# A change to a kernel

A Trainium2 kernel in raw Bass for eight cores. Each change is traced through the code before it is run; then its result is given, and at the end why.

## The inputs

From the reference program:

~~~python
kernel_name = 'mk_seq_postln_d1_jaxref_1024_0634b2'
def setup_inputs(seed: int = 0):
    np.random.seed(seed)
    _w = jnp.asarray
    def _L0_attn_setup():
        import jax, jax.numpy as jnp
        import numpy as np
        B, S, E, H, D = (2, 2048, 1024, 16, 64)
        key = jax.random.key(seed)
        ks = jax.random.split(key, 9)
        sc = 0.02
        return {'x': jax.random.normal(ks[0], (B, S, E), dtype=jnp.float32), 'Wq': jax.random.normal(ks[1], (H, E, D), dtype=jnp.float32) * sc, 'bq': jax.random.normal(ks[2], (H, D), dtype=jnp.float32) * sc, 'Wk': jax.random.normal(ks[3], (H, E, D), dtype=jnp.float32) * sc, 'bk': jax.random.normal(ks[4], (H, D), dtype=jnp.float32) * sc, 'Wv': jax.random.normal(ks[5], (H, E, D), dtype=jnp.float32) * sc, 'bv': jax.random.normal(ks[6], (H, D), dtype=jnp.float32) * sc, 'Wo': jax.random.normal(ks[7], (E, E), dtype=jnp.float32) * sc, 'bo': jax.random.normal(ks[8], (E,), dtype=jnp.float32) * sc}
    _L0_attn_in = _L0_attn_setup()
    def _L0_ffn_setup():
        import jax, jax.numpy as jnp
        import numpy as np
        DIM = 1024
        HIDDEN = 3072
        SCALE = 1.0 / 127.0
        def _dequant(w_int, dtype):
            return w_int.astype(dtype) * jnp.asarray(SCALE, dtype)
        key = jax.random.key(seed)
        k_x, k_g, k_u, k_d = jax.random.split(key, 4)
        x = jax.random.normal(k_x, (4, 2048, DIM), dtype=jnp.float32)
        w_gate = jax.random.randint(k_g, (HIDDEN, DIM), -127, 128, dtype=jnp.int32)
        w_up = jax.random.randint(k_u, (HIDDEN, DIM), -127, 128, dtype=jnp.int32)
        w_down = jax.random.randint(k_d, (DIM, HIDDEN), -127, 128, dtype=jnp.int32)
        return {'x': x, 'w_gate': w_gate, 'w_up': w_up, 'w_down': w_down}
    _L0_ffn_in = _L0_ffn_setup()
    _d = {
        "L0_attn_x": _L0_attn_in["x"],
        "L0_attn_Wq": _L0_attn_in["Wq"],
        "L0_attn_bq": _L0_attn_in["bq"],
        "L0_attn_Wk": _L0_attn_in["Wk"],
        "L0_attn_bk": _L0_attn_in["bk"],
        "L0_attn_Wv": _L0_attn_in["Wv"],
        "L0_attn_bv": _L0_attn_in["bv"],
        "L0_attn_Wo": _L0_attn_in["Wo"],
        "L0_attn_bo": _L0_attn_in["bo"],
        "L0_ffn_w_gate": _L0_ffn_in["w_gate"],
        "L0_ffn_w_up": _L0_ffn_in["w_up"],
        "L0_ffn_w_down": _L0_ffn_in["w_down"],
    }
    _x0 = _d["L0_attn_x"]
    _d["L0_attn_x"] = jax.random.normal(jax.random.fold_in(jax.random.key(seed), 1), (4, 4096, 1024), dtype=_x0.dtype)
    del _x0
    return _d
~~~

## The kernel

This version passes the check below. Parts that the changes do not touch are left out, as marked.

~~~python
import numpy as np
import ml_dtypes
from contextlib import ExitStack
import concourse.bass as bass
import concourse.mybir as mybir
from concourse.bass_utils import run_bass_kernel_spmd
F32 = mybir.dt.float32
BF16 = mybir.dt.bfloat16
I32 = mybir.dt.int32
AF = mybir.ActivationFunctionType
ALU = mybir.AluOpType
SEQ, EMB, NHEAD, DHEAD, HID = 4096, 1024, 16, 64, 3072
NPAIR, NEC, NHC = 8, 8, 24
NQ = 2048
NTC = SEQ // 128
SCALE = 0.125
FS2 = 1.0 / (127.0 * 127.0)
EPS = 1e-5
NSLOT = 7
LAG = 3
GAP = 1.5
NY2 = 4
SBUF0 = 16512
KB = 1024
class Plan:
    def __init__(self):
        self.tiles = []
        self.blocks = []
        self.block_tiles = []
        self.units = []
        self.unit_no = {}
        self.row_units = []
        self.pe = []
        self.act = []
        self.dve = []
        self.masked = {}
# ... lines 37 to 52 left out
    def _first_units(self):
        for i in range(8):
            self._unit('K', 0, i)
            self._unit('V', 0, 2 * i)
            self._unit('V', 0, 2 * i + 1)
            if i % 2:
                self._unit('Q', 0, i // 2)
            if 1 <= i <= 4:
                self._unit('V', 1, i - 1)
    def _attention(self):
        slots = self._slots()
        n = len(self.tiles)
        steps = []
        for k, (first, last) in enumerate(slots):
            steps += [(first + (last - first) * e / 8, k, e) for e in range(8)]
        norms, parts = {}, []
        for g in range(n + LAG):
            b4 = g - LAG
            if b4 >= 0 and b4 < n - LAG:
                self.pe.append(('PV', (b4, b4 % 2)))
            if g < n:
                self.pe.append(('S', g))
                self.act.append(('X', g))
                for qt in norms.pop(g - 2, ()):
                    self.act.append(('R', qt))
                    norms.setdefault(-g - 1, []).append(qt)
                self._steps(steps, g + 0.5, norms, g)
                if g - 1 in self.masked:
                    self.dve.append(('M', g - 1))
                if parts:
                    self.dve.append(('B', parts.pop(0)))
                for qt in norms.pop(-g, ()):
                    self.dve.append(('N', qt))
                if b4 >= 0:
                    if b4 < n - LAG:
                        self.pe.append(('PV', (b4, 1 - b4 % 2)))
                    self._block_end(b4, parts)
                self._steps(steps, g + 1, norms, g)
        self.dve.append(('M', n - 1))
        self._steps(steps, 2 * n, norms, n - 1)
        for some in norms.values():
            self.act.extend(('R', qt) for qt in some if ('R', qt) not in self.act)
            self.dve.extend(('N', qt) for qt in some)
        for qt in range(4):
            self._unit('T', qt)
        for g in range(n - LAG, n):
            self.pe.append(('PV', (g, g % 2)))
            self._unit('T', 4 + g - (n - LAG))
            self.pe.append(('PV', (g, 1 - g % 2)))
            self._block_end(g, parts)
        self._unit('T', 7)
    def _block_end(self, g, parts):
        p, t, _, _, _ = self.tiles[g]
        b = 4 * p + t
        if g == self.block_tiles[b][-1]:
            self.dve.append(('D', b))
            parts.extend((b, i) for i in range(4))
            if b == len(self.blocks) - 1:
                self.dve.extend(('B', x) for x in parts)
    def _steps(self, steps, now, norms, g):
        while steps and steps[0][0] < now:
            _, k, e = steps.pop(0)
            self.pe.append(('R', (k, e)))
            if e == 7 and k:
                no = self.row_units[k - 1]
                self.dve.append(('E', no))
                if self.units[no][0] == 'W' and self.units[no][2] == 1:
                    norms.setdefault(g, []).append(self.units[no][1])
    def _slots(self):
        def kq(p):
            return [('K', p, 0), ('K', p, 1), ('Q', p, 0), ('K', p, 2), ('K', p, 3), ('Q', p, 1),
                    ('K', p, 4), ('K', p, 5), ('Q', p, 2), ('K', p, 6), ('K', p, 7), ('Q', p, 3)]
        def v(g, first, last):
            return [('V', g, i) for i in range(first, last)]
        beside = [(0, 68, kq(1) + v(1, 4, 10)), (68, 136, v(1, 10, 16) + kq(2)),
                  (136, 204, kq(3) + v(2, 0, 6)), (204, 272, v(2, 6, 12) + kq(4)),
                  (272, 340, v(2, 12, 16) + kq(5) + v(3, 0, 2)), (340, 408, v(3, 2, 8) + kq(6)),
                  (408, 440, v(3, 8, 16)), (440, 476, kq(7)[:9]), (476, 490, kq(7)[9:]),
                  (492, 540, [('W', qt, half) for qt in range(8) for half in range(2)])]
        slots = []
        for first, last, units in beside:
            each = (last - first) / len(units)
            for i, unit in enumerate(units):
                self.row_units.append(self._new(*unit))
                slots.append((first + each * i, first + each * (i + 1) - GAP))
        slots.append((last, last + 1))
        return slots
    def _network(self):
        def waves(*ws):
            for w in ws:
                self.pe.append(('G', w))
                self.act.append(('G', w))
                self.dve.append(('H', w))
        waves(0, 1, 2)
        for qt in range(8, 16):
            self._unit('W', qt, 0)
            self._unit('W', qt, 1)
            self.act.append(('R', qt))
            waves(2 * qt - 13)
            self.dve.append(('N', qt))
            waves(2 * qt - 12)
            self._unit('T', qt)
        waves(*range(19, 48))
        for half in range(2):
            if half:
                waves(*range(48, 96))
            for qt in range(8 * half, 8 * half + 8):
                self._unit('Y', qt, 0)
                if qt % 8:
                    self.dve.append(('N', 16 + qt - 1))
                self._unit('Y', qt, 1)
                self.act.append(('R', 16 + qt))
            self.dve.append(('N', 16 + qt))
    def _new(self, *unit):
        self.unit_no[unit] = len(self.units)
        self.units.append(unit)
        return self.unit_no[unit]
    def _unit(self, *unit):
        u = self._new(*unit)
        self.pe.append(('U', u))
        self.dve.append(('E', u))
    def done(self, *unit):
        return self.unit_no[unit] + 1
def build():
# ... lines 177 to 188 left out
    ]:
        d[name] = nc.dram_tensor(name, list(shape), dt, kind="ExternalInput").ap()
    y = nc.dram_tensor('y', [NQ, EMB], F32, kind="ExternalOutput").ap()
    es.enter_context(nc.sbuf_tensor('arena', [128, 207 * KB], mybir.dt.uint8))
    def place(name, kb, shape, dt):
        return nc.alloc_sbuf_tensor_at(name, list(shape), dt, offset=SBUF0 + int(kb * KB))
    o_allT = place('o_allT', 0, [128, NPAIR, NQ], BF16)
    x1T = place('x1T', 0, [128, NEC, NQ], BF16)
    xT = place('xT', 32, [128, NEC, SEQ], BF16)
    x1 = place('x1', 32, [128, 16, EMB], BF16)
# ... lines 199 to 201 left out
    V2 = place('V2', 96, [128, 2, NTC, 2, 3, 64], BF16)
    wo_sb = place('wo_sb', 96, [128, NPAIR, EMB], BF16)
# ... lines 204 to 209 left out
    wq_sb = place('wq_sb', 168, [128, 2, NEC, 128], BF16)
    wk_sb = place('wk_sb', 172, [128, 2, NEC, 128], BF16)
    wv_sb = place('wv_sb', 176, [128, 2, NEC, 256], BF16)
    xq_sb = place('xq_sb', 176, [128, 2, EMB], F32)
    PT = place('PT', 184, [128, NSLOT, 2, 512], BF16)
# ... lines 215 to 218 left out
    ident = place('ident_sb', 206, [128, 128], BF16)
# ... lines 220 to 227 left out
    ps_s = [es.enter_context(nc.psum_tensor(f'ps_s{i}', [128, 2, 512], F32)) for i in range(2)]
    ps_u = [es.enter_context(nc.psum_tensor(f'ps_u{i}', [128, 512], F32)) for i in range(2)]
    ps_o = es.enter_context(nc.psum_tensor('ps_o', [128, 2, 512], F32))
    def own(ec, qt, part):
        return xT[part, ec, qt * 1024:(qt + 1) * 1024].rearrange("p (c k) -> p c k", k=128)[:, :, 0:64]
    def hslot(hc):
        return (hc + 8) % NHC
    plan = Plan()
    ntile = len(plan.tiles)
    def sem(name):
        return es.enter_context(nc.semaphore(name))
# ... lines 239 to 242 left out
    sem_xin = [sem(f'sem_xin{i}') for i in range(8)]
    sem_wk = [sem(f'sem_wk{i}') for i in range(2)]
    sem_wq = [sem(f'sem_wq{i}') for i in range(2)]
    sem_wv = [sem(f'sem_wv{i}') for i in range(2)]
    sem_wo = sem('sem_wo')
# ... lines 248 to 250 left out
    sem_unit = sem('sem_unit')
    sem_ev = sem('sem_ev')
    sem_s = sem('sem_s')
    sem_exp = sem('sem_exp')
    sem_mask = sem('sem_mask')
    sem_half = sem('sem_half')
    sem_pv = sem('sem_pv')
    sem_low = sem('sem_low')
    sem_o = sem('sem_o')
    sem_sum = sem('sem_sum')
    sem_rb = sem('sem_rb')
    sem_on = sem('sem_on')
# ... lines 263 to 267 left out
    sem_n = sem('sem_n')
# ... lines 269 to 275 left out
    with nc.Block() as block:
        @block.sync
        def _(sp):
            for name, dst in consts:
                sp.dma_start(dst[:], d[name]).then_inc(sem_const, 16)
            sp.dma_start(bv_sb[:], d['bv'][:, 0:2]).then_inc(sem_const, 16)
            for g in range(2, 4):
                sp.wait_ge(sem_ev, plan.done('V', g - 2, 15))
                sp.dma_start(bv_sb[:, g % 2], d['bv'][:, g]).then_inc(sem_bv[g % 2], 16)
            sp.wait_ge(sem_s, plan.block_tiles[4 * 6 + 3][-1] + 1)
            sp.dma_start(bo_sb[:], d['bo']).then_inc(sem_bo, 16)
            for qt in range(16):
                if qt < 2:
                    sp.wait_ge(sem_unit, plan.done('V', 3, 15))
                else:
                    sp.wait_ge(sem_ev, plan.done('W', qt - 2, 1))
                sp.dma_start(xq_sb[:, qt % 2], d['xq'][qt * 128:(qt + 1) * 128]).then_inc(
                    sem_xq[qt % 2], 16)
            for j in range(16):
                sp.wait_ge(sem_n, 16 + j + 1)
                sp.dma_start(y[j * 128:(j + 1) * 128], y2[:, j % NY2]).then_inc(sem_y[j % NY2], 16)
            for i in range(NY2):
                sp.wait_ge(sem_y[i], 16 * (16 // NY2))
        @block.gpsimd
        def _(pool):
            def load_qk(p):
                if p >= 2:
                    pool.wait_ge(sem_unit, plan.done('K', p - 2, 7))
                    pool.wait_ge(sem_unit, plan.done('Q', p - 2, 3))
                pool.dma_start(wk_sb[:, p % 2], d['wk'][p]).then_inc(sem_wk[p % 2], 16)
                pool.dma_start(wq_sb[:, p % 2], d['wq'][p]).then_inc(sem_wq[p % 2], 16)
            def load_v(g):
                if g >= 2:
                    pool.wait_ge(sem_unit, plan.done('V', g - 2, 15))
                pool.dma_start(wv_sb[:, g % 2], d['wv'][g]).then_inc(sem_wv[g % 2], 16)
            def load_x(b):
                pool.dma_start(xT[:, :, b * 512:(b + 1) * 512], d['x'][b]).then_inc(sem_xin[b], 16)
            def add_bias(qt):
                pool.wait_ge(sem_xq[qt % 2], 16 * (qt // 2 + 1))
                pool.tensor_add(xq_sb[:, qt % 2], xq_sb[:, qt % 2], bo_sb[:]).then_inc(sem_xqb, 1)
            def load_gu(i):
                if i >= 4:
                    pool.wait_ge(sem_u, 2 * (i - 3))
                hc = i % NHC
                pool.dma_start(wgb[:, i % 4], d['wg'][hc]).then_inc(sem_wgu[i % 4], 16)
                pool.dma_start(wub[:, i % 4], d['wu'][hc]).then_inc(sem_wgu[i % 4], 16)
            pool.dma_start(wk_sb[:, 0], d['wk'][0]).then_inc(sem_wk[0], 16)
            load_x(0)
            load_v(0)
            pool.memset(V2[:, :, :, :, 1, :], 1.0).then_inc(sem_set, 1)
            pool.memset(eps_sb[:], EPS).then_inc(sem_set, 1)
            load_x(1)
            load_v(1)
            pool.dma_start(wq_sb[:, 0], d['wq'][0]).then_inc(sem_wq[0], 16)
            for b in range(2, 8):
                load_x(b)
# ... lines 332 to 336 left out
            for p in range(4, NPAIR):
                load_qk(p)
            pool.wait_ge(sem_pv, plan.block_tiles[4 * 5 + 3][-1] + 1)
            pool.dma_start(wo_sb[:], d['wo']).then_inc(sem_wo, 16)
            pool.wait_ge(sem_bo, 16)
            add_bias(0)
            add_bias(1)
            pool.wait_ge(sem_unit, plan.done('K', 7, 7))
            pool.wait_ge(sem_unit, plan.done('Q', 7, 3))
            for i in range(4):
                load_gu(i)
            for qt in range(2, 10):
                add_bias(qt)
            for qt in range(10, 16):
                load_gu(qt - 6)
                add_bias(qt)
            pool.wait_ge(sem_pv, ntile)
            pool.wait_ge(sem_n, 16)
            for c in range(6):
                pool.dma_start(wd_sb[:, 4 * c:4 * c + 4],
# ... lines 357 to 359 left out
                load_gu(i)
        @block.tensor
        def _(pe):
            def project(unit, ps, e, rows, **where):
                kind, a, i = unit
                first = rows.start == 0
                if kind == 'K':
                    inst = pe.matmul(ps[:], wk_sb[rows, a % 2, e, :], xT[rows, e, i * 512:(i + 1) * 512],
                              start=(first and e == 0), stop=(e == 7), skip_group_check=True, **where)
                elif kind == 'Q':
                    inst = pe.matmul(ps[:].rearrange("p (c k) -> p c k", k=64), wq_sb[rows, a % 2, e, :],
                              own(e, i, rows), start=(first and e == 0), stop=(e == 7),
                              skip_group_check=True, **where)
                elif kind == 'V':
                    c, h = 2 * i + e // 4, e // 4
                    for ec in (2 * (e % 4), 2 * (e % 4) + 1):
                        inst = pe.matmul(ps[:, h * 256:(h + 1) * 256], xT[rows, ec, c * 128:(c + 1) * 128],
                                  wv_sb[rows, a % 2, ec, :], start=(first and h == 0 and ec == 0),
                                  stop=(ec == 7), skip_group_check=True, **where)
                else:
                    qt, half = a, i
                    inst = pe.matmul(ps[:], o_allT[rows, e, qt * 128:(qt + 1) * 128],
                              wo_sb[rows, e, half * 512:(half + 1) * 512],
                              start=(first and e == 0), stop=(e == 7), skip_group_check=True, **where)
                return inst
            def inputs(unit):
                kind, a, i = unit
                if kind == 'K':
                    pe.wait_ge(sem_wk[a % 2], 16 * (a // 2 + 1))
                    if a == 0:
                        pe.wait_ge(sem_xin[i], 16)
                elif kind == 'Q':
                    pe.wait_ge(sem_wq[a % 2], 16 * (a // 2 + 1))
                elif kind == 'V':
                    pe.wait_ge(sem_wv[a % 2], 16 * (a // 2 + 1))
                else:
                    pe.wait_ge(sem_wo, 16)
                    pe.wait_ge(sem_on, 2 * (4 * 7 + a // 4 + 1))
            def bank_free(no):
                if no >= 2:
                    pe.wait_ge(sem_ev, no - 1)
            def whole(no):
                bank_free(no)
                inputs(plan.units[no])
                for e in range(8):
                    inst = project(plan.units[no], ps_u[no % 2], e, slice(0, 128))
                return inst
            def slot_step(k, e):
                lower = plan.row_units[k] if k < len(plan.row_units) else None
                upper = plan.row_units[k - 1] if k else None
                if lower is not None:
                    if e == 0:
                        bank_free(lower)
                        inputs(plan.units[lower])
                    inst = project(plan.units[lower], ps_u[lower % 2], e, slice(0, 64),
                                   tile_position=(0, 0))
                    if e == 7:
                        inst.then_inc(sem_low, 1)
                if upper is not None:
                    if e == 0:
                        pe.wait_ge(sem_low, k)
                    inst = project(plan.units[upper], ps_u[upper % 2], e, slice(64, 128),
                                   tile_position=(64, 0))
                    if e == 7:
                        inst.then_inc(sem_unit, 1)
            def transposed(qt, ps):
                pe.wait_ge(sem_n, qt + 1)
                out = ps[:].bitcast(BF16).rearrange("p (e k) -> p e k", k=128)
                for ec in range(NEC):
                    inst = pe.transpose(out[:, ec, :], x1[:, qt, ec * 128:(ec + 1) * 128], ident[:])
                return inst
            def down(unit, ps):
                _, qt, half = unit
                if qt % 8 == 0 and half == 0:
                    pe.wait_ge(sem_h, 48 * (qt // 8 + 1))
                    pe.wait_ge(sem_wd, 16 * 6)
                for hc in range(NHC):
                    inst = pe.matmul(ps[:], hT[:, hslot(hc), (qt % 8) * 128:(qt % 8 + 1) * 128],
                                     wd_sb[:, hc, half * 512:(half + 1) * 512],
                                     start=(hc == 0), stop=(hc == NHC - 1))
                return inst
            def scores(g):
                p, t, pieces, _, place = plan.tiles[g]
                if place == 0:
                    pe.wait_ge(sem_ev, plan.done('K', p, 2 * t + 1))
                    pe.wait_ge(sem_ev, plan.done('Q', p, t))
                if g >= 2:
                    pe.wait_ge(sem_exp, g - 1)
                for kc, c0, n in pieces:
                    for h in range(2):
                        r = slice(64 * h, 64 * h + 64)
                        inst = pe.matmul(ps_s[g % 2][:, h, c0:c0 + n],
                                         K2T[r, p % 2, kc * 128:(kc + 1) * 128],
                                         Q2T[r, p % 2, (t + 1) * 512 - n:(t + 1) * 512],
                                         start=True, stop=True, tile_position=(64 * h, 0))
                inst.then_inc(sem_s, 1)
            def products(g, second):
                p, t, pieces, _, place = plan.tiles[g]
                b = 4 * p + t
                first_pass = second == g % 2
                if first_pass:
                    if place == 0:
                        pe.wait_ge(sem_ev, plan.done('V', p // 2, 4 * t + 3))
                        if b:
                            pe.wait_ge(sem_o, b)
                    if g in plan.masked:
                        pe.wait_ge(sem_mask, plan.masked[g] + 1)
                    else:
                        pe.wait_ge(sem_exp, g + 1)
                else:
                    pe.wait_ge(sem_half, g + 1)
                for kc, c0, n in pieces:
                    for r0, h in ((0, second), (64, 1 - second)):
                        rows = slice(r0, r0 + 64)
                        v = V2[rows, (p // 2) % 2, kc, p % 2, h:h + 2, :]
                        inst = pe.matmul(ps_o[:, h, 512 - n:512], v.rearrange("k s d -> k (s d)"), PT[rows, g % NSLOT, h, c0:c0 + n],
                                         start=(first_pass and place == 0),
                                         stop=(g == plan.block_tiles[b][-1] and not first_pass),
                                         tile_position=(r0, 0), skip_group_check=True)
                inst.then_inc(sem_half if first_pass else sem_pv, 1)
            def wave(w):
                i, half = w // 2, w % 2
                bank, hc = ps_s[w % 2], i % NHC
                q1 = (w // 48) * 1024 + half * 512
                if w < 2:
                    pe.wait_ge(sem_exp, ntile - 1 + w)
                if half == 0:
                    pe.wait_ge(sem_wgu[i % 4], 32 * (i // 4 + 1))
                if hc == 0:
                    pe.wait_ge(sem_ev, plan.done('T', q1 // 128 + 3))
                if w >= 2:
                    pe.wait_ge(sem_silu, w - 1)
                for ec in range(NEC):
                    inst = pe.matmul(bank[:, 0, :], wgb[:, i % 4, ec, :], x1T[:, ec, q1:q1 + 512],
                                     start=(ec == 0), stop=(ec == NEC - 1))
                inst.then_inc(sem_g, 1)
                if w >= 2:
                    pe.wait_ge(sem_h, w - 1)
                for ec in range(NEC):
                    inst = pe.matmul(bank[:, 1, :], wub[:, i % 4, ec, :], x1T[:, ec, q1:q1 + 512],
                                     start=(ec == 0), stop=(ec == NEC - 1))
                inst.then_inc(sem_u, 1)
            pe.wait_ge(sem_const, 16 * (len(consts) + 1))
            pe.wait_ge(sem_set, 2)
            for what, no in plan.pe:
                if what == 'U':
                    unit, ps = plan.units[no], ps_u[no % 2]
                    if unit[0] == 'T':
                        bank_free(no)
                        inst = transposed(unit[1], ps)
                    elif unit[0] == 'Y':
                        bank_free(no)
                        inst = down(unit, ps)
                    else:
                        inst = whole(no)
                    inst.then_inc(sem_unit, 1)
                elif what == 'R':
                    slot_step(*no)
                elif what == 'S':
                    scores(no)
                elif what == 'PV':
                    products(*no)
                else:
                    wave(no)
        @block.scalar
        def _(act):
            act.wait_ge(sem_set, 2)
            for what, no in plan.act:
                if what == 'X':
                    cols = plan.tiles[no][3]
                    act.wait_ge(sem_s, no + 1)
                    if no >= NSLOT:
                        act.wait_ge(sem_pv, no - NSLOT + 1)
                    act.activation(PT[:, no % NSLOT, :, 0:cols], ps_s[no % 2][:, :, 0:cols], AF.Exp,
                                   scale=SCALE).then_inc(sem_exp, 1)
                elif what == 'R':
                    act.wait_ge(sem_mv, no + 1)
                    act.activation(ln_sb[:, no % 2], mv[:, no % 2, 1:2], AF.Ln,
                                   bias=eps_sb[:]).then_inc(sem_ln, 1)
                    act.wait_ge(sem_ln, no + 1)
                    act.activation(rs[:, no % 2], ln_sb[:, no % 2], AF.Exp,
                                   scale=-0.5).then_inc(sem_rs, 1)
                else:
                    act.wait_ge(sem_g, no + 1)
                    if no >= 2:
                        act.wait_ge(sem_h, no - 1)
                    act.activation(gs[:, no % 2], ps_s[no % 2][:, 0, :], AF.Silu,
                                   scale=1.0 / 127.0).then_inc(sem_silu, 1)
        @block.vector
        def _(dve):
            def project(unit, ps):
                kind, a, i = unit
                if kind == 'K':
                    dve.tensor_scalar(K2T[:, a % 2, i * 512:(i + 1) * 512], ps[:],
                                      bk_sb[:, a:a + 1], None, ALU.add).then_inc(sem_ev, 1)
                elif kind == 'Q':
                    dve.tensor_scalar(Q2T[:, a % 2, i * 512:(i + 1) * 512], ps[:],
                                      bq_sb[:, a:a + 1], None, ALU.add).then_inc(sem_ev, 1)
                else:
                    bias = bv_sb[:, a % 2].rearrange("p (s d) -> p s d", d=64)
                    if i == 0 and a >= 2:
                        dve.wait_ge(sem_bv[a % 2], 16)
                    src = ps[:].rearrange("p (c s d) -> p c s d", c=2, d=64)
                    for pair in range(2):
                        f = slice(2 * pair, 2 * pair + 2)
                        inst = dve.tensor_add(
                            V2[:, a % 2, 2 * i:2 * i + 2, pair, 0:3:2, :], src[:, :, f, :],
                            bias[:, f, :].unsqueeze(1).broadcast_to([128, 2, 2, 64]))
                    inst.then_inc(sem_ev, 1)
            def normalised(b, part):
                p, t = plan.blocks[b]
                low, high = slice(0, 64), slice(64, 128)
                if part == 0:
                    dve.wait_ge(sem_o, b + 1)
                    if b:
                        dve.wait_ge(sem_on, 2 * b)
                    dve.tensor_copy(rb_sb[low, :], o_sb[high, 0, :]).then_inc(sem_sum, 1)
                    dve.tensor_copy(rb_sb[high, :], o_sb[low, 1, :]).then_inc(sem_sum, 1)
# ... lines 578 to 581 left out
                else:
                    dve.wait_ge(sem_rb, 2 * (b + 1))
                    for h, rows in enumerate((low, high)):
                        dve.tensor_mul(o_allT[rows, p, t * 512:(t + 1) * 512], o_sb[rows, h, :],
                                       rb_sb[rows, :]).then_inc(sem_on, 1)
            def statistics(row, half, norm):
                dve.bn_stats(st[:, norm % 2, half, :], row).then_inc(sem_bn, 1)
                if half == 1:
                    dve.wait_ge(sem_bn, 2 * norm + 2)
                    dve.bn_aggr(mv[:, norm % 2, :], st[:, norm % 2]).then_inc(sem_mv, 1)
            def rows_out(unit, ps, no):
                _, qt, half = unit
                cols = slice(half * 512, (half + 1) * 512)
                if half == 0:
                    dve.wait_ge(sem_xqb, qt + 1)
                    if qt >= 2:
                        dve.wait_ge(sem_n, qt - 1)
                dve.tensor_add(y1[:, qt % 2, cols], ps[:], xq_sb[:, qt % 2, cols]).then_inc(sem_ev, 1)
                dve.wait_ge(sem_ev, no + 1)
                statistics(y1[:, qt % 2, cols], half, qt)
            def down(unit, ps, no):
                _, qt, half = unit
                cols = slice(half * 512, (half + 1) * 512)
                if half == 0 and qt >= NY2:
                    dve.wait_ge(sem_y[qt % NY2], 16 * (qt // NY2))
                dve.scalar_tensor_tensor(y2[:, qt % NY2, cols], ps[:], FS2, x1[:, qt, cols],
                                         ALU.mult, ALU.add).then_inc(sem_ev, 1)
                dve.wait_ge(sem_ev, no + 1)
                statistics(y2[:, qt % NY2, cols], half, 16 + qt)
            dve.wait_ge(sem_const, 16 * (len(consts) + 1))
            for what, no in plan.dve:
                if what == 'E':
                    unit, ps = plan.units[no], ps_u[no % 2]
                    dve.wait_ge(sem_unit, no + 1)
                    if unit[0] == 'W':
                        rows_out(unit, ps, no)
                    elif unit[0] == 'T':
                        qt = unit[1]
                        dve.tensor_copy(x1T[:, :, qt * 128:(qt + 1) * 128],
                                        ps[:].bitcast(BF16).rearrange("p (e k) -> p e k", k=128)
                                        ).then_inc(sem_ev, 1)
                    elif unit[0] == 'Y':
                        down(unit, ps, no)
                    else:
                        project(unit, ps)
                elif what == 'M':
                    dve.wait_ge(sem_exp, no + 1)
                    for kc, c0, n in plan.tiles[no][2]:
                        part = PT[:, no % NSLOT, :, c0:c0 + 64]
                        inst = dve.tensor_mul(part, part,
                                              mask_sb[:].unsqueeze(1).broadcast_to([128, 2, 64]))
                    inst.then_inc(sem_mask, 1)
                elif what == 'D':
                    dve.wait_ge(sem_pv, plan.block_tiles[no][-1] + 1)
                    if no:
                        dve.wait_ge(sem_on, 2 * no)
                    dve.tensor_copy(o_sb[:], ps_o[:]).then_inc(sem_o, 1)
                elif what == 'B':
                    normalised(*no)
                elif what == 'N':
# ... lines 642 to 646 left out
                    dve.tensor_scalar(dst, src, mv[:, no % 2, 0:1], rs[:, no % 2],
                                      ALU.subtract, ALU.mult).then_inc(sem_n, 1)
                else:
                    q0 = (no % 2) * 512
                    dve.wait_ge(sem_u, no + 1)
                    dve.wait_ge(sem_silu, no + 1)
                    if no == 48:
                        dve.wait_ge(sem_unit, plan.done('Y', 7, 1))
                    dve.tensor_mul(hT[:, hslot((no // 2) % NHC), q0:q0 + 512], ps_s[no % 2][:, 1, :],
                                   gs[:, no % 2]).then_inc(sem_h, 1)
# ... lines 657 to 671 left out
    def qk_tiles(W):
        fm = np.ascontiguousarray(np.transpose(W, (1, 0, 2)).reshape(EMB, EMB))
        out = np.empty((NPAIR, 128, NEC, 128), np.float32)
        for p in range(NPAIR):
            blk = fm[:, 128 * p:128 * (p + 1)]
            out[p] = blk.reshape(NEC, 128, 128).transpose(1, 0, 2)
        return np.ascontiguousarray(out)
# ... lines 679 to 697 left out
def own_rows(r):
    return np.concatenate([np.arange(128 * c + 64 * r, 128 * c + 64 * r + 64) for c in range(NTC)])
def _key_order(r):
    own = np.arange(64 * r, 64 * r + 64)
    return np.concatenate([own, (own + 64) % 128])
def _mask(r):
    keys, rows = _key_order(r), np.arange(64 * r, 64 * r + 64)
    return np.ascontiguousarray((keys[:, None] <= rows[None, :]).astype(ml_dtypes.bfloat16))
# ... lines 706 to 726 left out
~~~

## The check

Each version is built for the chip and then run in the instruction-level simulator with its race detector on. The run must end, and the outputs must be finite and agree with the reference within bounds. A version can fail by a data race, a semaphore race, a deadlock, NaN or inf, wrong values, a read of memory that it has not written, or a refusal by the build. The simulator fills memory that was never written with NaN and refuses most reads of bytes that still belong to an earlier tile.

## Change 1, to the kernel above

~~~diff
--- before.py
+++ after.py
@@ -18,7 +18,6 @@
 EPS = 1e-5
 NSLOT = 7
 LAG = 3
-GAP = 1.5
 NY2 = 4
 SBUF0 = 16512
 KB = 1024
@@ -29,7 +28,6 @@
         self.block_tiles = []
         self.units = []
         self.unit_no = {}
-        self.row_units = []
         self.pe = []
         self.act = []
         self.dve = []
@@ -60,83 +58,84 @@
             if 1 <= i <= 4:
                 self._unit('V', 1, i - 1)
     def _attention(self):
-        slots = self._slots()
+        steps = self._beside()
         n = len(self.tiles)
-        steps = []
-        for k, (first, last) in enumerate(slots):
-            steps += [(first + (last - first) * e / 8, k, e) for e in range(8)]
         norms, parts = {}, []
-        for g in range(n + LAG):
-            b4 = g - LAG
-            if b4 >= 0 and b4 < n - LAG:
-                self.pe.append(('PV', (b4, b4 % 2)))
-            if g < n:
-                self.pe.append(('S', g))
-                self.act.append(('X', g))
-                for qt in norms.pop(g - 2, ()):
-                    self.act.append(('R', qt))
-                    norms.setdefault(-g - 1, []).append(qt)
-                self._steps(steps, g + 0.5, norms, g)
-                if g - 1 in self.masked:
-                    self.dve.append(('M', g - 1))
+        nxt = 0
+        for g in range(0, n, 2):
+            for m in (g, g + 1):
+                self.pe.append(('S', m))
+                self.act.append(('X', m))
+            self.act.extend(('R', qt) for qt in norms.get(g - 2, ()))
+            self.dve.extend(('N', qt) for qt in norms.get(g - 4, ()))
+            self._steps(steps, g + 2, norms, g)
+            for m in (g - 2, g - 1):
+                if m in self.masked:
+                    self.dve.append(('M', m))
                 if parts:
                     self.dve.append(('B', parts.pop(0)))
-                for qt in norms.pop(-g, ()):
-                    self.dve.append(('N', qt))
-                if b4 >= 0:
-                    if b4 < n - LAG:
-                        self.pe.append(('PV', (b4, 1 - b4 % 2)))
-                    self._block_end(b4, parts)
-                self._steps(steps, g + 1, norms, g)
-        self.dve.append(('M', n - 1))
-        self._steps(steps, 2 * n, norms, n - 1)
-        for some in norms.values():
-            self.act.extend(('R', qt) for qt in some if ('R', qt) not in self.act)
-            self.dve.extend(('N', qt) for qt in some)
-        for qt in range(4):
-            self._unit('T', qt)
-        for g in range(n - LAG, n):
-            self.pe.append(('PV', (g, g % 2)))
-            self._unit('T', 4 + g - (n - LAG))
-            self.pe.append(('PV', (g, 1 - g % 2)))
-            self._block_end(g, parts)
+            ended = False
+            while nxt <= g + 1 - LAG and not ended:
+                self.pe.append(('PV', nxt))
+                ended = self._block_end(nxt, parts)
+                nxt += 1
+        self._steps(steps, n, norms, n)
+        for m in (n - 2, n - 1):
+            self.dve.append(('M', m))
+        for m in (n - 4, n - 2, n):
+            self.act.extend(('R', qt) for qt in norms.get(m, ()) if m > n - 4)
+            self.dve.extend(('N', qt) for qt in norms.get(m, ()))
+        self._unit('W', 8, 0)
+        self._unit('W', 8, 1)
         self._unit('T', 7)
+        for m in range(nxt, n):
+            self.pe.append(('PV', m))
+            self._block_end(m, parts)
     def _block_end(self, g, parts):
         p, t, _, _, _ = self.tiles[g]
         b = 4 * p + t
-        if g == self.block_tiles[b][-1]:
-            self.dve.append(('D', b))
-            parts.extend((b, i) for i in range(4))
-            if b == len(self.blocks) - 1:
-                self.dve.extend(('B', x) for x in parts)
+        if g != self.block_tiles[b][-1]:
+            return False
+        self.dve.append(('D', b))
+        parts.extend((b, i) for i in range(4))
+        if b == len(self.blocks) - 1:
+            self.dve.extend(('B', x) for x in parts)
+        return True
     def _steps(self, steps, now, norms, g):
         while steps and steps[0][0] < now:
-            _, k, e = steps.pop(0)
-            self.pe.append(('R', (k, e)))
-            if e == 7 and k:
-                no = self.row_units[k - 1]
+            _, unit, e = steps.pop(0)
+            if e == 0:
+                self._new(*unit)
+            no = self.unit_no[unit]
+            self.pe.append(('U', no, e, e))
+            if e == 7:
                 self.dve.append(('E', no))
-                if self.units[no][0] == 'W' and self.units[no][2] == 1:
-                    norms.setdefault(g, []).append(self.units[no][1])
-    def _slots(self):
+                if unit[0] == 'W' and unit[2] == 1:
+                    norms.setdefault(g, []).append(unit[1])
+    def _beside(self):
         def kq(p):
             return [('K', p, 0), ('K', p, 1), ('Q', p, 0), ('K', p, 2), ('K', p, 3), ('Q', p, 1),
                     ('K', p, 4), ('K', p, 5), ('Q', p, 2), ('K', p, 6), ('K', p, 7), ('Q', p, 3)]
         def v(g, first, last):
             return [('V', g, i) for i in range(first, last)]
+        def rows(qts):
+            out = []
+            for qt in qts:
+                out += [('W', qt, 0), ('W', qt, 1)]
+                if qt:
+                    out.append(('T', qt - 1))
+            return out
         beside = [(0, 68, kq(1) + v(1, 4, 10)), (68, 136, v(1, 10, 16) + kq(2)),
                   (136, 204, kq(3) + v(2, 0, 6)), (204, 272, v(2, 6, 12) + kq(4)),
                   (272, 340, v(2, 12, 16) + kq(5) + v(3, 0, 2)), (340, 408, v(3, 2, 8) + kq(6)),
-                  (408, 440, v(3, 8, 16)), (440, 476, kq(7)[:9]), (476, 490, kq(7)[9:]),
-                  (492, 540, [('W', qt, half) for qt in range(8) for half in range(2)])]
-        slots = []
+                  (408, 440, v(3, 8, 16)), (440, 476, kq(7)[:9]), (476, 492, kq(7)[9:]),
+                  (494, 544, rows(range(8)))]
+        steps = []
         for first, last, units in beside:
             each = (last - first) / len(units)
             for i, unit in enumerate(units):
-                self.row_units.append(self._new(*unit))
-                slots.append((first + each * i, first + each * (i + 1) - GAP))
-        slots.append((last, last + 1))
-        return slots
+                steps += [(first + each * (i + e / 8), unit, e) for e in range(8)]
+        return steps
     def _network(self):
         def waves(*ws):
             for w in ws:
@@ -144,14 +143,19 @@
                 self.act.append(('G', w))
                 self.dve.append(('H', w))
         waves(0, 1, 2)
-        for qt in range(8, 16):
+        self.act.append(('R', 8))
+        self.dve.append(('N', 8))
+        for qt in range(9, 16):
             self._unit('W', qt, 0)
             self._unit('W', qt, 1)
             self.act.append(('R', qt))
-            waves(2 * qt - 13)
+            waves(2 * qt - 15)
             self.dve.append(('N', qt))
-            waves(2 * qt - 12)
-            self._unit('T', qt)
+            self._unit('T', qt - 1)
+            waves(2 * qt - 14)
+        waves(17)
+        self._unit('T', 15)
+        waves(18)
         waves(*range(19, 48))
         for half in range(2):
             if half:
@@ -169,7 +173,7 @@
         return self.unit_no[unit]
     def _unit(self, *unit):
         u = self._new(*unit)
-        self.pe.append(('U', u))
+        self.pe.append(('U', u, 0, 7))
         self.dve.append(('E', u))
     def done(self, *unit):
         return self.unit_no[unit] + 1
@@ -228,8 +232,8 @@
     ps_s = [es.enter_context(nc.psum_tensor(f'ps_s{i}', [128, 2, 512], F32)) for i in range(2)]
     ps_u = [es.enter_context(nc.psum_tensor(f'ps_u{i}', [128, 512], F32)) for i in range(2)]
     ps_o = es.enter_context(nc.psum_tensor('ps_o', [128, 2, 512], F32))
-    def own(ec, qt, part):
-        return xT[part, ec, qt * 1024:(qt + 1) * 1024].rearrange("p (c k) -> p c k", k=128)[:, :, 0:64]
+    def own(ec, qt):
+        return xT[:, ec, qt * 1024:(qt + 1) * 1024].rearrange("p (c k) -> p c k", k=128)[:, :, 0:64]
     def hslot(hc):
         return (hc + 8) % NHC
     plan = Plan()
@@ -253,9 +257,7 @@
     sem_s = sem('sem_s')
     sem_exp = sem('sem_exp')
     sem_mask = sem('sem_mask')
-    sem_half = sem('sem_half')
     sem_pv = sem('sem_pv')
-    sem_low = sem('sem_low')
     sem_o = sem('sem_o')
     sem_sum = sem('sem_sum')
     sem_rb = sem('sem_rb')
@@ -360,74 +362,42 @@
                 load_gu(i)
         @block.tensor
         def _(pe):
-            def project(unit, ps, e, rows, **where):
+            def project(unit, ps, e):
                 kind, a, i = unit
-                first = rows.start == 0
+                if e == 0:
+                    if kind == 'K':
+                        pe.wait_ge(sem_wk[a % 2], 16 * (a // 2 + 1))
+                        if a == 0:
+                            pe.wait_ge(sem_xin[i], 16)
+                    elif kind == 'Q':
+                        pe.wait_ge(sem_wq[a % 2], 16 * (a // 2 + 1))
+                    elif kind == 'V':
+                        pe.wait_ge(sem_wv[a % 2], 16 * (a // 2 + 1))
+                    else:
+                        pe.wait_ge(sem_wo, 16)
+                        pe.wait_ge(sem_on, 2 * (4 * 7 + a // 4 + 1))
                 if kind == 'K':
-                    inst = pe.matmul(ps[:], wk_sb[rows, a % 2, e, :], xT[rows, e, i * 512:(i + 1) * 512],
-                              start=(first and e == 0), stop=(e == 7), skip_group_check=True, **where)
+                    inst = pe.matmul(ps[:], wk_sb[:, a % 2, e, :], xT[:, e, i * 512:(i + 1) * 512],
+                                     start=(e == 0), stop=(e == 7))
                 elif kind == 'Q':
-                    inst = pe.matmul(ps[:].rearrange("p (c k) -> p c k", k=64), wq_sb[rows, a % 2, e, :],
-                              own(e, i, rows), start=(first and e == 0), stop=(e == 7),
-                              skip_group_check=True, **where)
+                    inst = pe.matmul(ps[:].rearrange("p (c k) -> p c k", k=64), wq_sb[:, a % 2, e, :],
+                                     own(e, i), start=(e == 0), stop=(e == 7))
                 elif kind == 'V':
                     c, h = 2 * i + e // 4, e // 4
                     for ec in (2 * (e % 4), 2 * (e % 4) + 1):
-                        inst = pe.matmul(ps[:, h * 256:(h + 1) * 256], xT[rows, ec, c * 128:(c + 1) * 128],
-                                  wv_sb[rows, a % 2, ec, :], start=(first and h == 0 and ec == 0),
-                                  stop=(ec == 7), skip_group_check=True, **where)
+                        inst = pe.matmul(ps[:, h * 256:(h + 1) * 256], xT[:, ec, c * 128:(c + 1) * 128],
+                                         wv_sb[:, a % 2, ec, :], start=(ec == 0), stop=(ec == 7))
                 else:
                     qt, half = a, i
-                    inst = pe.matmul(ps[:], o_allT[rows, e, qt * 128:(qt + 1) * 128],
-                              wo_sb[rows, e, half * 512:(half + 1) * 512],
-                              start=(first and e == 0), stop=(e == 7), skip_group_check=True, **where)
+                    inst = pe.matmul(ps[:], o_allT[:, e, qt * 128:(qt + 1) * 128],
+                                     wo_sb[:, e, half * 512:(half + 1) * 512],
+                                     start=(e == 0), stop=(e == 7))
                 return inst
-            def inputs(unit):
-                kind, a, i = unit
-                if kind == 'K':
-                    pe.wait_ge(sem_wk[a % 2], 16 * (a // 2 + 1))
-                    if a == 0:
-                        pe.wait_ge(sem_xin[i], 16)
-                elif kind == 'Q':
-                    pe.wait_ge(sem_wq[a % 2], 16 * (a // 2 + 1))
-                elif kind == 'V':
-                    pe.wait_ge(sem_wv[a % 2], 16 * (a // 2 + 1))
-                else:
-                    pe.wait_ge(sem_wo, 16)
-                    pe.wait_ge(sem_on, 2 * (4 * 7 + a // 4 + 1))
-            def bank_free(no):
-                if no >= 2:
-                    pe.wait_ge(sem_ev, no - 1)
-            def whole(no):
-                bank_free(no)
-                inputs(plan.units[no])
-                for e in range(8):
-                    inst = project(plan.units[no], ps_u[no % 2], e, slice(0, 128))
-                return inst
-            def slot_step(k, e):
-                lower = plan.row_units[k] if k < len(plan.row_units) else None
-                upper = plan.row_units[k - 1] if k else None
-                if lower is not None:
-                    if e == 0:
-                        bank_free(lower)
-                        inputs(plan.units[lower])
-                    inst = project(plan.units[lower], ps_u[lower % 2], e, slice(0, 64),
-                                   tile_position=(0, 0))
-                    if e == 7:
-                        inst.then_inc(sem_low, 1)
-                if upper is not None:
-                    if e == 0:
-                        pe.wait_ge(sem_low, k)
-                    inst = project(plan.units[upper], ps_u[upper % 2], e, slice(64, 128),
-                                   tile_position=(64, 0))
-                    if e == 7:
-                        inst.then_inc(sem_unit, 1)
-            def transposed(qt, ps):
-                pe.wait_ge(sem_n, qt + 1)
+            def transposed(qt, ps, e):
+                if e == 0:
+                    pe.wait_ge(sem_n, qt + 1)
                 out = ps[:].bitcast(BF16).rearrange("p (e k) -> p e k", k=128)
-                for ec in range(NEC):
-                    inst = pe.transpose(out[:, ec, :], x1[:, qt, ec * 128:(ec + 1) * 128], ident[:])
-                return inst
+                return pe.transpose(out[:, e, :], x1[:, qt, e * 128:(e + 1) * 128], ident[:])
             def down(unit, ps):
                 _, qt, half = unit
                 if qt % 8 == 0 and half == 0:
@@ -453,30 +423,24 @@
                                          Q2T[r, p % 2, (t + 1) * 512 - n:(t + 1) * 512],
                                          start=True, stop=True, tile_position=(64 * h, 0))
                 inst.then_inc(sem_s, 1)
-            def products(g, second):
+            def products(g):
                 p, t, pieces, _, place = plan.tiles[g]
                 b = 4 * p + t
-                first_pass = second == g % 2
-                if first_pass:
-                    if place == 0:
-                        pe.wait_ge(sem_ev, plan.done('V', p // 2, 4 * t + 3))
-                        if b:
-                            pe.wait_ge(sem_o, b)
-                    if g in plan.masked:
-                        pe.wait_ge(sem_mask, plan.masked[g] + 1)
-                    else:
-                        pe.wait_ge(sem_exp, g + 1)
-                else:
-                    pe.wait_ge(sem_half, g + 1)
+                if place == 0:
+                    pe.wait_ge(sem_ev, plan.done('V', p // 2, 4 * t + 3))
+                    if b:
+                        pe.wait_ge(sem_o, b)
+                if g in plan.masked:
+                    pe.wait_ge(sem_mask, plan.masked[g] + 1)
+                else:
+                    pe.wait_ge(sem_exp, g + 1)
                 for kc, c0, n in pieces:
-                    for r0, h in ((0, second), (64, 1 - second)):
-                        rows = slice(r0, r0 + 64)
-                        v = V2[rows, (p // 2) % 2, kc, p % 2, h:h + 2, :]
-                        inst = pe.matmul(ps_o[:, h, 512 - n:512], v.rearrange("k s d -> k (s d)"), PT[rows, g % NSLOT, h, c0:c0 + n],
-                                         start=(first_pass and place == 0),
-                                         stop=(g == plan.block_tiles[b][-1] and not first_pass),
-                                         tile_position=(r0, 0), skip_group_check=True)
-                inst.then_inc(sem_half if first_pass else sem_pv, 1)
+                    for h in range(2):
+                        v = V2[:, (p // 2) % 2, kc, p % 2, h:h + 2, :]
+                        inst = pe.matmul(ps_o[:, h, 512 - n:512], v.rearrange("k s d -> k (s d)"),
+                                         PT[:, g % NSLOT, h, c0:c0 + n], start=(place == 0),
+                                         stop=(g == plan.block_tiles[b][-1]), skip_group_check=True)
+                inst.then_inc(sem_pv, 1)
             def wave(w):
                 i, half = w // 2, w % 2
                 bank, hc = ps_s[w % 2], i % NHC
@@ -501,24 +465,25 @@
                 inst.then_inc(sem_u, 1)
             pe.wait_ge(sem_const, 16 * (len(consts) + 1))
             pe.wait_ge(sem_set, 2)
-            for what, no in plan.pe:
+            for what, no, *span in plan.pe:
                 if what == 'U':
                     unit, ps = plan.units[no], ps_u[no % 2]
-                    if unit[0] == 'T':
-                        bank_free(no)
-                        inst = transposed(unit[1], ps)
-                    elif unit[0] == 'Y':
-                        bank_free(no)
+                    if span[0] == 0 and no >= 2:
+                        pe.wait_ge(sem_ev, no - 1)
+                    if unit[0] == 'Y':
                         inst = down(unit, ps)
                     else:
-                        inst = whole(no)
-                    inst.then_inc(sem_unit, 1)
-                elif what == 'R':
-                    slot_step(*no)
+                        for e in range(span[0], span[1] + 1):
+                            if unit[0] == 'T':
+                                inst = transposed(unit[1], ps, e)
+                            else:
+                                inst = project(unit, ps, e)
+                    if span[1] == 7:
+                        inst.then_inc(sem_unit, 1)
                 elif what == 'S':
                     scores(no)
                 elif what == 'PV':
-                    products(*no)
+                    products(no)
                 else:
                     wave(no)
         @block.scalar
~~~

### Trace

1. The diff, hunk by hunk.
 - `GAP` and `row_units` are removed.
 - `_attention` is regrouped in pairs of tiles, with one `('PV', m)` per tile. W 8 moves into its tail.
 - `_block_end` returns a flag. `_steps` numbers units at e == 0 and emits `('U', no, e, e)`.
 - `_beside` replaces `_slots`; T 0..6 join the W units.
 - `_network` puts R/N 8 after waves 0..2, and T lags by one.
 - `own`, `project`, `transposed` and `products` use all 128 rows; `sem_half` and `sem_low` go.
 - The PE loop unpacks `*span`.
 Parts of `__init__`, `_prep_shared`, `kernel` and `normalised` are left out and not guessed at.

2. Tile count. The slots step by 68 per pair, so n = 8·68 = 544, which is even. Own columns of 512 with 8t full chunks and 8 diagonal ones (2304 columns) fit 5 + 8t tiles: 5, 13, 21, 29, in all 68. `range(0, n, 2)` covers 0..543.

3. Does X starve for PT slots? X(m) waits `sem_pv >= m - 6`, so PV(m-7) must be done. In group g, S(g), S(g+1) are issued while earlier groups have emitted PV up to g-4, or g-5 at worst after an `ended` break. X(g+1) needs PV(g-6), which is emitted. S(g+1) needs X(g-1). No circle.

4. Masks. PV(g-2) in group g needs M(g-2), which DVE has in the same group after the E entries. Those E entries need PE steps placed before the PV. The tail adds M 542 and 543; the loop ended at 541. PV 541, 542, 543 come after them. Each mask appears once, in order.

5. Block end. D(b) waits `sem_on >= 2b`, so all four B parts of b-1 must precede it. The shortest block has 5 tiles. If e1 is its predecessor's last tile, met in group g1 with e1 = g1-3, then e1+5 = g1+2 is first allowed in group g1+4. Parts are popped two per group at g1+2 and g1+4, before the PV loop. With e1 = g1-2 there is more room. Block 31 ends at 543 and gets its parts by `extend`, with `parts` empty before. The next block's first PV waits `sem_o` from a D that waits on earlier PE work and, by `sem_on`, on the B parts of the block before it.

6. Unit numbering. The steps of a unit are monotone and do not overlap another unit's, so `_new` at e == 0 gives unit order, and E at e == 7 follows it. All steps lie below 544, so the tail W 8 numbers follow T 6. Each start waits `sem_ev >= no - 1`, the release of the bank `no % 2`. `sem_unit` counts one per unit.

7. Do T units wait for an N issued later? 23 units share 50 tiles, 2.174 each. W(0,1) has e = 7 at 494 + 1.875·2.174 = 498.08, group 498; R 0 is in group 500 and N 0 in group 502, before `_steps`. T 0 begins at 494 + 4·2.174 = 502.70, group 502, so N 0 precedes that group's E entries. For q ≥ 1 the distance is 3.125 units = 6.79, at least six by group. Last: W(6,1) at 535.03, group 534, N 6 at 538; T 6 starts at 541.83, group 540.

8. Tail norms. W(7,1) e = 7 is at 541.55, so `norms[540] = [7]`. R 7 was emitted at g = 542, and the filter `m > n - 4` excludes it the second time. N 7 comes from m = 540. T 7 follows and waits `sem_n >= 8`, with N 7 ahead of the W 8 evacuations. W(8,0) needs `sem_n >= 7` (N 6, group 538), `sem_xqb >= 9` (pool's `range(2, 10)`, whose xq load waits for W(6,1)) and `sem_on >= 62`, block 30. Block 30 ends at 514, so its parts are out by about 522. W 4 needs block 29 (ends 493, parts by about 500) and starts at 517.9. All precede their users.

9. Overlay of `x1T` on `o_allT`. Both are at 0 with the same shape. E(T q) overwrites columns 128q of every pair. Both W(q) halves read them earlier on PE, and E waits `sem_unit` of the later T. The Trainium skill's TensorE page says matmuls complete in program order, so that count covers the W reads. The late B parts of block 31 write columns 1536..2047, not touched by T 0..7. `x1` at 32..64 KiB lies over `xT`; the last K/Q steps end by 492, before any W, hence before N 0.

10. K, Q, V deadlines. Pair 7: t = 2 starts at 494 and needs K 5, Q 2 (by 476); t = 3 at 515 needs K 7, Q 3 (by 492). Pair 6 t = 2 starts at 426 and V(3,11) ends at 424. Pair 4 t = 3 starts at 311 and V(2,15) ends near 287. S(68p) is issued after all steps below 68p. Overwrites: K(2) goes over pair 0 after S 67; V(2,0) starts near 181 against PV 135, emitted by about 140; V(3,0) near 332 against PV 271. Evacuation waits on the later PE unit, so reads are complete.

11. PSUM flags. In V, `start=(ec == 0)` now also fires for h = 1 in the bank of h = 0. The zero region clears bits, not data, by the skill's PSUM page, and h = 0 has finished all eight ec at e = 3. Interleaved S and PV matmuls use other banks. In `products`, `start=(place == 0)` hits each h bank once if tile place 0 has one piece. The earlier version set the flag per piece too, and the packing begins with a 512-column chunk, which covers the bank. Banks: 4 + 2 + 2 = 8.

12. Shapes. V2 `[:, …, h:h+2, :]` flattens to 128 adjacent columns, with 128 rows of PT as the moving operand, and output is 128 partitions: head values and ones sums in the old halves. Summing 128 rows at once equals the two former passes. Row-tiled scores still place h = 0 and h = 1 in different banks. `transposed` writes eight bf16 blocks of 128, exactly 2 KiB, and e = 7 returns the instruction that raises `sem_unit`. `span` is [0, 7] for Y.

13. `_network`. Waves: 0..2, then for qt = 9..15, 2qt-15 and 2qt-14 give 3..16, then 17, 18, 19..: none missing. T(qt-1) needs N(qt-1), emitted a round earlier; T 15 follows N 15. `load_gu(qt-6)` needs waves to 2qt-19, while PE before W(qt) has reached 2qt-16. For example `add_bias(11)` waits `sem_u >= 4`, and wave 3 precedes W 10. Wave 18 uses i = 9, loaded at qt = 15. Wave 1 waits for T 7, whose E precedes D 31 on DVE. `mv`, `rs` and `y1` slots are released by `sem_n >= qt - 1`, always already emitted. Later waves, Y and H are as before.

14. Removed waits. `sem_half` separated row-tile passes into one bank, and those passes no longer exist. `sem_low` served the lower/upper split, also gone. Neither name remains in a printed line.

15. Weighing. No suspicion survives. The riskiest new access is E(T q) writing `x1T` over `o_allT` in the midst of attention, closed by `dve.wait_ge(sem_unit, no + 1)` behind both W halves. The closest schedule point is T 0 in group 502, closed by N being appended before `_steps`. Residual risk is in the unseen plan lines. The forecast is a pass.

Verdict before the run: it passes the check (chance of passing: 90 in 100).

### Result

The version passed the check. It also gave the right result on a Trainium2 chip.

## Why change 1 passed

A near version deadlocked:

~~~text
DeadlockException: Deadlock detected!
simulate(): machine quiescent with 5 timeline(s) still parked — deadlock:
  Core 0: PE waits for DVE, DVE waits for PE.
  Core 0: PE is stuck at I-6046 (EventSemaphore, just before kernel.py:404): sem_n (Sem142) is 0 and must be >= 1. DVE I-12642 (TensorScalarPtr, kernel.py:616) would add 1, but comes 3 instructions after I-12639, where DVE is stuck; 31 more instructions would add to it.
  Core 0: DVE is stuck at I-12639 (EventSemaphore, just before kernel.py:589): sem_unit (Sem127) is 164 and must be >= 165. PE I-6066 (Matmult, kernel.py:404) would add 1, but comes 20 instructions after I-6046, where PE is stuck; 75 more instructions would add to it.
[cut]
~~~

From that version to this one:

~~~diff
--- before.py
+++ after.py
@@ -67,7 +67,6 @@
                 self.pe.append(('S', m))
                 self.act.append(('X', m))
-                for qt in norms.pop(m - 4, ()):
-                    self.act.append(('R', qt))
-                    norms.setdefault(-m - 2, []).append(qt)
+            self.act.extend(('R', qt) for qt in norms.get(g - 2, ()))
+            self.dve.extend(('N', qt) for qt in norms.get(g - 4, ()))
             self._steps(steps, g + 2, norms, g)
             for m in (g - 2, g - 1):
@@ -76,6 +75,4 @@
                 if parts:
                     self.dve.append(('B', parts.pop(0)))
-                for qt in norms.pop(-m - 2, ()):
-                    self.dve.append(('N', qt))
             ended = False
             while nxt <= g + 1 - LAG and not ended:
@@ -86,8 +83,7 @@
         for m in (n - 2, n - 1):
             self.dve.append(('M', m))
-        for m, some in norms.items():
-            if m >= 0:
-                self.act.extend(('R', qt) for qt in some)
-            self.dve.extend(('N', qt) for qt in some)
+        for m in (n - 4, n - 2, n):
+            self.act.extend(('R', qt) for qt in norms.get(m, ()) if m > n - 4)
+            self.dve.extend(('N', qt) for qt in norms.get(m, ()))
         self._unit('W', 8, 0)
         self._unit('W', 8, 1)
~~~

The place most exposed is T 0, now interleaved with attention. PE's `transposed` waits `sem_n >= 1`, which N 0 alone supplies first, so N 0 must precede `('E', no)` of T 0 in DVE's list.

The last step of W(0,1) is at 494 + 1.875·50/23 = 498.08, recorded as `norms[498]`. T 0 runs from 502.70 to its last step at 504.60, so its E is appended in group 504. `self.dve.extend(('N', qt) for qt in norms.get(g - 4, ()))` puts N 0 in group 502, ahead of `self._steps(...)`.

In the near version, `norms.pop(m - 4, ())` gave R 0 in group 502 under key -504. `norms.pop(-m - 2, ())` released N 0 at m = 502, in group 504, after `_steps` had appended T 0's E. The message shows this: 160 K/Q/V units plus four W units make T 0 number 164, and DVE is stuck at `sem_unit` 164, needing 165. The instruction that would raise `sem_n` comes 3 later, while PE needs `sem_n` 1. Only T 0 is that close: later T units have their last step four units (8.70) after their W's, T 0's three (6.52).

The rule comes from the code and the message: each engine waits in its listed order.

The trace in hindsight. The forecast was right. Step 7 decided it: it placed W(0,1) in group 498, R 0 in 500, N 0 in 502 and T 0's start at 502.70, and step 15 named N "being appended before `_steps`" as the closing line. The order inside group 502 is not itself what saves T 0, since its E is appended only in group 504; the near version put N 0 behind that E. These numbers recount correctly. Steps 2, 5, 8 and 10 take tile and block lengths from the left-out `__init__`, and step 11 rests openly on "if tile place 0 has one piece". The simulator and chip results settle those doubts for this input.

To carry over. When a dependent unit is interleaved into a schedule that appends work by group, place the producer's entry, on its own engine's list, ahead of every entry that waits for work the other engine issues at or after that unit's first step. Here that entry is the unit's own evacuation, appended at its last step. Check the first unit too, whose distance may be shortest.
